# A change to a kernel

A Trainium2 kernel in Tile for eight cores. Each change is traced through the code before it is run; then its result is given, and at the end why.

## The inputs

From the reference program:

~~~python
kernel_name = 'mk_pixart_resid_d1_seqx_r4_7ef65d'
~~~

The reference program's inputs, by name, type and shape, before any split over the cores:

~~~text
x: bfloat16 [16, 128, 256]
ctx_1024: bfloat16 [16, 128, 256]
cond_1024: bfloat16 [16, 256]
L0_xcond_ln1_w: bfloat16 [256]
L0_xcond_ln1_b: bfloat16 [256]
L0_xcond_ln2_w: bfloat16 [256]
L0_xcond_ln2_b: bfloat16 [256]
L0_xcond_Wq: bfloat16 [1024, 256]
L0_xcond_Wkv: bfloat16 [2048, 256]
L0_xcond_Wo: bfloat16 [256, 1024]
L0_ffn_router_DE: bfloat16 [256, 8]
L0_ffn_w1_eDF: bfloat16 [8, 256, 704]
L0_ffn_w3_eDF: bfloat16 [8, 256, 704]
L0_ffn_w2_eFD: bfloat16 [8, 704, 256]
L0_ffn_ws1_DF: bfloat16 [256, 704]
L0_ffn_ws3_DF: bfloat16 [256, 704]
L0_ffn_ws2_FD: bfloat16 [704, 256]
~~~

## The kernel

This version passes the check below.

~~~python
import concourse.bass as bass
import concourse.tile as tile
from concourse import mybir
from concourse.libnrt import PhysicalAddress, get_dma_mask_from_physical, logical_to_physical_core_id
F32 = mybir.dt.float32
F16 = mybir.dt.float16
BF = mybir.dt.bfloat16
U32 = mybir.dt.uint32
I32 = mybir.dt.int32
ALU = mybir.AluOpType
ACT = mybir.ActivationFunctionType
AX = mybir.AxisListType
PSUM = bass.MemoryType.PSUM
ET = mybir.EngineType
B3 = ("core_a", "core_b", "hbm")
NF = 6
FT = 704 - 5 * 128
CAP = 64
def engines_to_root(arm, rank):
    core, root = (logical_to_physical_core_id(arm.logical - arm.logical % 8 + r, arm.node_id_4) for r in (rank, 0))
    return get_dma_mask_from_physical(core, root)
def nrow(c):
    return 128 if c < 5 else FT
def wchunk(w13, d, j, c):
    return w13[:, d, j * 768 + c * 128 : j * 768 + c * 128 + nrow(c)]
def input_shard_spec():
    return {
        "x": (B3, None, None),
        "ctx_1024": (B3, None, None),
        "cond_1024": (B3, None),
    }
def kernel(tc: tile.TileContext, ins: dict, outs: list) -> None:
    nc = tc.nc
    x, ctx, cond = ins["x"], ins["ctx_1024"], ins["cond_1024"]
    out = outs[0]
    with (
        tc.tile_pool(name="w", bufs=1) as wp,
        tc.tile_pool(name="sb", bufs=2) as sb,
        tc.tile_pool(name="s3", bufs=4) as s3,
        tc.tile_pool(name="pb", bufs=4, space=PSUM) as pb,
    ):
        xin = wp.tile([128, 2, 256], BF, name="xin")
        cin = wp.tile([128, 2, 256], BF, name="cin")
        cb = wp.tile([128, 392], BF, name="cb_s")
        cf = wp.tile([128, 136], F32, name="cf_s")
        ci = wp.tile([128, 8 * CAP], F16, name="ci_s")
        pvr = wp.tile([4, 256], BF, name="pvr")
        pvs = wp.tile([2, 256], BF, name="pvs")
        wqT = wp.tile([128, 2, 1024], BF, name="wqT")
        wkvT = wp.tile([128, 2, 2048], BF, name="wkvT")
        woT = wp.tile([128, 8, 256], BF, name="woT")
        rt = wp.tile([128, 2, 8], BF, name="rt")
        pieces = [slice(2, 5, 2), slice(8, 13, 2), slice(6, 15, 8), slice(3, 6, 2), slice(9, 14, 2), slice(7, 16, 8)]
        units = [list(range(16))[p] for p in pieces]
        ev = [wp.tile([128, len(u), 256], BF, name=f"ev{i}") for i, u in enumerate(units)]
        res = [wp.tile([128, 256], BF, name=f"res{b}") for b in range(2)]
        nc.sync.dma_start(out=xin[:], in_=x[:, :, :].rearrange("b p d -> p b d"))
        nc.sync.dma_start(out=cin[:], in_=ctx[:, :, :].rearrange("b p d -> p b d"))
        nc.gpsimd.dma_start(out=pvr[2:4, :], in_=cond[:, :])
        ln = [ins["L0_xcond_" + n][:].rearrange("(o d) -> o d", o=1) for n in ("ln2_w", "ln2_b", "ln1_w", "ln1_b")]
        nc.scalar.dma_start(out=pvr[1:2, :], in_=ln[1])
        nc.gpsimd.dma_start(out=pvr[0:1, :], in_=ln[0])
        diff = wp.tile([128, 128], F32, name="diff")
        nc.gpsimd.iota(diff[:], [[1, 128]], base=0, channel_multiplier=-1, allow_small_or_imprecise_dtypes=True)
        for i in range(2):
            nc.gpsimd.dma_start(out=pvs[i : i + 1, :], in_=ln[2 + i])
        wkv_d = ins["L0_xcond_Wkv"]
        wq_d = ins["L0_xcond_Wq"]
        for g in range(2):
            rows = slice(g * 512, g * 512 + 512)
            nc.sync.dma_start_transpose(out=wqT[:, :, rows], in_=wq_d[rows, :])
            nc.sync.dma_start_transpose(out=wkvT[:, :, rows], in_=wkv_d[rows, :])
        nc.sync.dma_start_transpose(out=wkvT[:, :, 1024:2048], in_=wkv_d[1024:2048, :])
        nc.sync.dma_start_transpose(out=woT[:], in_=ins["L0_xcond_Wo"][:, :])
        identb, ltb, onesb, e64 = cb[:, 0:128], cb[:, 128:256], cb[:, 256:384], cb[:, 384:392]
        identf, iota8 = cf[:, 0:128], cf[:, 128:136]
        vv = nc.vector
        wu = wp.tile([128, 128], BF, name="wu")
        vv.memset(wu[:], 0.0)
        vv.memset(onesb, 1.0)
        mhalf = wp.tile([128, 2], F32, name="mhalf")
        vv.memset(mhalf[:], -0.5)
        va = wp.tile([128, 4, 16, 65], BF, name="va")
        vv.memset(va[:, :, :, 64:65], 1.0)
        W13, W2 = {}, {}
        for e in [8, 0, 1, 2, 3, 4, 5, 6, 7]:
            w13 = wp.tile([128, 2, 1472], BF, name=f"w13_{e}")
            w2 = wp.tile([128, NF, 256], BF, name=f"w2_{e}")
            if e < 8:
                s1, s3_, s2 = ins["L0_ffn_w1_eDF"][e], ins["L0_ffn_w3_eDF"][e], ins["L0_ffn_w2_eFD"][e]
            else:
                s1, s3_, s2 = ins["L0_ffn_ws1_DF"][:, :], ins["L0_ffn_ws3_DF"][:, :], ins["L0_ffn_ws2_FD"][:, :]
            nc.sync.dma_start(out=w13[:, :, 0:704], in_=s1.rearrange("(t p) f -> p t f", p=128))
            nc.sync.dma_start(out=w13[:, :, 768:1472], in_=s3_.rearrange("(t p) f -> p t f", p=128))
            vv.memset(w2[FT:128, 5, :], 0.0)
            if e < 8:
                nc.sync.dma_start(out=w2[:, 0:5, :], in_=s2[0:640, :].rearrange("(t p) d -> p t d", p=128))
                nc.sync.dma_start(out=w2[0:FT, 5, :], in_=s2[640:704, :])
            W13[e], W2[e] = w13, w2
        hss = [wp.tile([128, NF, 128], BF, name=f"hss{b}") for b in range(2)]
        hTs = [wp.tile([128, NF, CAP], BF, name=f"hT{i}") for i in range(4)]
        for t in hss + hTs:
            vv.memset(t[FT:128, 5, :], 0.0)
        rtf = wp.tile([128, 2, 8], F32, name="rtf")
        lnf = wp.tile([128, 2, 4], F32, name="lnf")
        lnc = wp.tile([128, 2, 2], F32, name="lnc")
        lsc = wp.tile([128, 2, 2], F32, name="lsc")
        lbi = wp.tile([128, 2, 2], F32, name="lbi")
        kvT = [wp.tile([128, 2, 256], BF, name=f"kvT{b}") for b in range(2)]
        qT = [wp.tile([128, 8, 128], BF, name=f"qT{b}") for b in range(2)]
        kT = [wp.tile([128, 8, 256], BF, name=f"kT{b}") for b in range(2)]
        x2 = [wp.tile([128, 256], F32, name=f"x2_{b}") for b in range(2)]
        xn = [wp.tile([128, 256], BF, name=f"xn{b}") for b in range(2)]
        xnT = [wp.tile([128, 2, 128], BF, name=f"xnT{b}") for b in range(2)]
        mask = [wp.tile([128, 8], BF, name=f"mask{b}") for b in range(2)]
        Dg = [wp.tile([128, 8 * CAP], BF, name=f"Dg{b}") for b in range(2)]
        DT = [wp.tile([128, 4, 128], BF, name=f"DT{b}") for b in range(2)]
        on = [wp.tile([128, 16, 64], BF, name=f"on{b}") for b in range(2)]
        rcs = wp.tile([128, 32], F32, name="rcs")
        rtc = wp.tile([128, 2, 8], F32, name="rtc")
        vcopy, acopy = vv.tensor_copy, nc.scalar.copy
        wue = wp.tile([128, 1], BF, name="wue")
        def warm(n):
            for i in range(n):
                nc.tensor.matmul(pwu[:], wu[:], wu[:], start=True, stop=True)
        def transp(dst3, srcs, eng):
            p = pb.tile([128, 8, 128], BF, tag="pb", name="tp")
            for i, s in enumerate(srcs):
                nc.tensor.transpose(p[:, i, :], s, identb)
            eng(dst3, p[:, 0 : len(srcs), :])
        def ln_stat(b):
            sts = [s3.tile([128, 6], F32, name=f"st{j}") for j in range(2)]
            return sts, [lambda j=j: vv.bn_stats(sts[j][:], (cin, xin)[j][:, b, :]) for j in range(2)]
        def ln_rstd(sts):
            mv = s3.tile([128, 2, 2], F32, name="mv")
            t = s3.tile([128, 2], F32, name="rst")
            r = s3.tile([128, 2], F32, name="r")
            for j in (1, 0):
                vv.bn_aggr(mv[:, j, :], sts[j][:])
            for j, (mul, add) in ((1, (1.0 + 1e-5, 1e-10)), (0, (1.0, 1e-5))):
                vv.tensor_scalar(t[:, j : j + 1], mv[:, j, 1:2], mul, add, ALU.mult, ALU.add)
            nc.gpsimd.tensor_tensor(r[:], t[:], mhalf[:], ALU.pow)
            return mv, r
        def ln_first():
            mv = s3.tile([128, 2, 2], F32, name="mv")
            t = s3.tile([128, 2], F32, name="rst")
            r = s3.tile([128, 2], F32, name="r")
            for j, src in ((1, xin), (0, cin)):
                st = s3.tile([128, 6], F32, name=f"st{j}")
                vv.bn_stats(st[:], src[:, 0, :])
                vv.bn_aggr(mv[:, j, :], st[:])
                if j:
                    vv.tensor_scalar(t[:, 1:2], mv[:, 1, 1:2], 1.0 + 1e-5, 1e-10, ALU.mult, ALU.add)
                else:
                    vv.tensor_scalar(t[:, 0:1], mv[:, 0, 1:2], 1e-5, None, ALU.add)
                nc.gpsimd.tensor_tensor(r[:, j : j + 1], t[:, j : j + 1], mhalf[:, 0:1], ALU.pow)
            return mv, r
        def ln_norm(b, j, z):
            mv, r = z
            n = s3.tile([128, 256], BF, name="n")
            vv.tensor_scalar(n[:], (cin, xin)[j][:, b, :], mv[:, j, 0:1], r[:, j : j + 1], ALU.subtract, ALU.mult)
            return b, j, n
        def ln_T(z, engs="va"):
            b, j, n = z
            if engs == "vv":
                p = pb.tile([128, 2, 128], BF, tag="pb", name="tpk")
                ps_ = [p[:, d, :] for d in range(2)]
            else:
                ps_ = [pb.tile([128, 128], BF, tag="pb", name=f"tpk{d}")[:] for d in range(2)]
            for d in range(2):
                nc.tensor.transpose(ps_[d], n[:, d * 128 : d * 128 + 128], identb)
            for d in range(2):
                sc = lnc[:, d, 0:1] if j == 0 else lsc[:, b, d : d + 1]
                bi = lnc[:, d, 1:2] if j == 0 else lbi[:, b, d : d + 1]
                dst = kvT[b][:, d, j * 128 : j * 128 + 128]
                if engs[d] == "v":
                    vv.tensor_scalar(dst, ps_[d], sc, bi, ALU.mult, ALU.add)
                else:
                    nc.scalar.activation(dst, ps_[d], ACT.Identity, bias=bi, scale=sc)
        def proj_q(b, u, eng):
            p = pb.tile([128, 4, 128], F32, tag="pb", name="pq")
            for i in range(4):
                t = u * 4 + i
                for d in range(2):
                    nc.tensor.matmul(p[:, i, :], wqT[:, d, t * 128 : t * 128 + 128], kvT[b][:, d, 128:256], start=d == 0, stop=d == 1)
            eng(qT[b][:, u * 4 : u * 4 + 4, :], p[:])
        def proj_k(b, u, eng):
            p = pb.tile([128, 2, 256], F32, tag="pb", name="pk")
            for i in range(2):
                t = u * 2 + i
                for d in range(2):
                    nc.tensor.matmul(p[:, i, :], wkvT[:, d, t * 128 : t * 128 + 128], kvT[b][:, d, :], start=d == 0, stop=d == 1)
            eng(kT[b][:, u * 2 : u * 2 + 2, :], p[:])
        def proj_v(b, j, g, eng):
            p = pb.tile([128, 512], F32, tag="pb", name="pv_")
            for d in range(2):
                nc.tensor.matmul(p[:], kvT[b][:, d, j * 128 : j * 128 + 128], wkvT[:, d, 1024 + g * 512 : 1536 + g * 512], start=d == 0, stop=d == 1)
            eng(va[:, b * 2 + j, g * 8 : g * 8 + 8, 0:64], p[:].rearrange("p (h f) -> p h f", f=64))
        pa_cm = tc.tile_pool(name="pa", bufs=2, space=PSUM)
        pa = pa_cm.__enter__()
        pwu = pa.tile([128, 128], F32, tag="pa", name="pwu")
        PTs = {}
        def S(b, g):
            ps = pa.tile([128, 2, 2, 2, 128], F32, tag="pa", name="ps")
            for i in range(2):
                t = g * 2 + i
                for kt in range(2):
                    for par in range(2):
                        rows = slice(par * 64, par * 64 + 64)
                        nc.tensor.matmul(ps[:, par, i, kt, :], kT[b][rows, t, kt * 128 : kt * 128 + 128], qT[b][rows, t, :], start=True, stop=True)
            PT = s3.tile([128, 2, 2, 2, 128], BF, tag="PT", name="PT")
            nc.scalar.activation(PT[:], ps[:], ACT.Exp, scale=0.125)
            PTs[b, g] = PT
        def AV(b, *gs):
            pos_ = []
            for g in gs:
                PT = PTs.pop((b, g))
                po = pb.tile([128, 4, 65], F32, tag="pb", name="po")
                for h in range(4):
                    for kt in range(2):
                        nc.tensor.matmul(po[:, h, :], PT[:, h % 2, h // 2, kt, :], va[:, b * 2 + kt, g * 4 + h, :], start=kt == 0, stop=kt == 1)
                pos_.append(po)
            rc = [rcs[:, b * 16 + g * 4 : b * 16 + g * 4 + 4].unsqueeze(2) for g in gs]
            for r, po in zip(rc, pos_):
                vv.reciprocal(r, po[:, :, 64:65])
            for r, po, g in zip(rc, pos_, gs):
                vv.tensor_tensor(on[b][:, g * 4 : g * 4 + 4, :], po[:, :, 0:64], r.broadcast_to([128, 4, 64]), ALU.mult)
        ots = {}
        def on_T(b, half, eng=None):
            if half == 0:
                ots[b] = sb.tile([128, 8, 128], BF, tag="ot", name="ot")
            onf = on[b][:].rearrange("p h f -> p (h f)")
            transp(ots[b][:, half * 4 : half * 4 + 4, :], [onf[:, t * 128 : t * 128 + 128] for t in range(half * 4, half * 4 + 4)], eng or vcopy)
        mvs, rs, rhs_ = {}, {}, {}
        def postA(b):
            ot = ots[b]
            pw = pb.tile([128, 256], F32, tag="pb", name="pw")
            for t in range(8):
                nc.tensor.matmul(pw[:], ot[:, t, :], woT[:, t, :], start=t == 0, stop=t == 7)
            vv.tensor_tensor(x2[b][:], pw[:], xin[:, b, :], ALU.add)
        def postStat(b):
            st = s3.tile([128, 6], F32, name="st0")
            vv.bn_stats(st[:], x2[b][:])
            mv = s3.tile([128, 2], F32, name="mv2")
            vv.bn_aggr(mv[:], st[:])
            r = s3.tile([128, 2], F32, name="r")
            t = s3.tile([128, 1], F32, name="rst1")
            vv.tensor_scalar(t[:], mv[:, 1:2], 1e-5, None, ALU.add)
            nc.gpsimd.tensor_tensor(r[:, 0:1], t[:], mhalf[:, 0:1], ALU.pow)
            nc.gpsimd.tensor_scalar(r[:, 1:2], r[:, 0:1], 0.5, None, ALU.mult)
            mvs[b], rs[b] = mv, r
        def postN(b):
            vv.tensor_scalar(xn[b][:], x2[b][:], mvs[b][:, 0:1], rs[b][:, 0:1], ALU.subtract, ALU.mult)
        def postNT(b):
            p = (pb if b else pc_).tile([128, 2, 128], BF, tag="pb" if b else "h", name=f"tpn{b}")
            for d in range(2):
                nc.tensor.transpose(p[:, d, :], xn[b][:, d * 128 : d * 128 + 128], identb)
            nc.scalar.copy(xnT[b][:], p[:])
        xfTs = {}
        def postB(b):
            xfT = sb.tile([128, 2, 128], F32, tag="xfT", name="xfT")
            p = pc_.tile([128, 2, 128], F32, tag="h", name="tpf")
            for d in range(2):
                nc.tensor.transpose(p[:, d, :], x2[b][:, d * 128 : d * 128 + 128], identf)
            acopy(xfT[:], p[:])
            xfTs[b] = xfT
        m8s, ths = {}, {}
        def postC(b):
            xfT = xfTs[b]
            pr = pc_.tile([128, 8], F32, tag="h", name="pr")
            for d in range(2):
                nc.tensor.matmul(pr[:], xfT[:, d, :], rtc[:, d, :], start=d == 0, stop=d == 1)
            m8 = sb.tile([128, 8], F32, name="m8")
            vv.max(m8[:], pr[:])
            vv.tensor_scalar(mask[b][:], pr[:], m8[:, 0:1], None, ALU.is_equal)
            m8s[b] = m8
        def postG(b):
            th = sb.tile([128, 1], F32, name="th")
            nc.scalar.activation(th[:], m8s[b][:, 0:1], ACT.Tanh, scale=rs[b][:, 1:2])
            ths[b] = th
        def postD(b):
            pc = pb.tile([128, 8], F32, tag="pb", name="pc")
            nc.tensor.matmul(pc[:], onesb, e64, start=True, stop=False)
            if b == 1:
                nc.tensor.matmul(pc[:], onesb, mask[0][:], start=False, stop=False)
            nc.tensor.matmul(pc[:], ltb, mask[b][:], start=False, stop=True)
            gt = sb.tile([128, 1], F32, name="gt")
            vv.tensor_scalar(gt[:], ths[b][:], 0.5, 0.5, ALU.mult, ALU.add)
            junk = sb.tile([128, 8], F32, name="junk")
            slot = sb.tile([128, 1], F32, name="slot")
            vv.scalar_tensor_tensor(junk[:], pc[:], 1.0, mask[b][:], ALU.mult, ALU.mult, accum_out=slot[:])
            vv.tensor_scalar(Dg[b][:], ci[:], slot[:], gt[:], ALU.is_equal, ALU.mult)
        def postE(b):
            p = pc_.tile([128, 4, 128], BF, tag="h", name="tpd")
            for q in range(4):
                nc.tensor.transpose(p[:, q, :], Dg[b][:, q * 128 : q * 128 + 128], identb)
            vv.tensor_scalar(DT[b][:], p[:], 0.0, None, ALU.is_gt)
        def up(e, rhs, c0, k, n, dst, late=False):
            m = min(k, 5 - c0) * n
            p1 = pc_.tile([128, 512], F32, tag="h", name="p1")
            p3 = pc_.tile([128, 512], F32, tag="h", name="p3") if m else None
            for j, p in enumerate((p1, p3)):
                for c in range(c0, c0 + k):
                    if c < 5 or j == 0:
                        for d in range(2):
                            w = wchunk(W13[e], d, j, c) if c < 5 else W13[e][:, d, 640:768]
                            nc.tensor.matmul(p[:, (c - c0) * n : (c - c0 + 1) * n], w, rhs(d), start=d == 0, stop=d == 1)
            s = s3.tile([128, 512], BF, tag="s", name="s")
            def silu():
                nc.scalar.activation(s[:, 0 : k * n], p1[:, 0 : k * n], ACT.Silu)
            def mul():
                if m:
                    vv.tensor_tensor(dst[:, 0:m], s[:, 0:m], p3[:, 0:m], ALU.mult)
                if m < k * n:
                    vv.tensor_tensor(dst[0:FT, m : m + n], s[0:FT, m : m + n], p1[FT:128, m : m + n], ALU.mult)
            if late:
                return silu, mul
            silu()
            return mul
        def pair_tails(e):
            nc.gpsimd.tensor_copy(W13[e][:, :, 704:768], W13[e][:, :, 1408:1472])
        def h_shared(b, c0, k, late=False):
            return up(8, lambda d: xnT[b][:, d, :], c0, k, 128, hss[b][:, c0 : c0 + k, :].rearrange("p c t -> p (c t)"), late)
        started = set()
        HALF = slice(0, 128), slice(128, 256)
        def w2_shared(b, cs, col=slice(0, 256), stop=False):
            for c in cs:
                nc.tensor.matmul((acc[b] if b == 0 else acc1[col.start])[:], hss[b][:, c, :], W2[8][:, c, col], start=(b, col.start) not in started, stop=stop and c == cs[-1])
                started.add((b, col.start))
        hts, acc1 = {}, {}
        def h_exp(e):
            hts[e] = hTs[e % 4]
            return up(e, lambda d: xgT[d][:, e * CAP : e * CAP + CAP], 0, NF, CAP, hts[e][:].rearrange("p c t -> p (c t)"))
        ops = {}
        def w2_exp(e):
            q, i = e // 2, e % 2
            if i == 0:
                ops[q] = pb.tile([128, 2, 128], F32, tag="pb", name="oT")
            for d in range(2):
                for c in range(NF):
                    nc.tensor.matmul(ops[q][:, d, i * CAP : i * CAP + CAP], W2[e][:, c, d * 128 : d * 128 + 128], hts[e][:, c, :], start=c == 0, stop=c == NF - 1)
        def oT_copy(q, eng2=None):
            oTs = sb.tile([128, 2, 128], BF, tag="oTs", name="oTs")
            if eng2:
                vcopy(oTs[:, 0, :], ops[q][:, 0, :])
                eng2(oTs[:, 1, :], ops[q][:, 1, :])
            else:
                vcopy(oTs[:], ops[q][:])
            ops[q] = oTs
        def scat(q):
            oTs = ops[q]
            p = pb.tile([128, 2, 128], BF, tag="pb", name="otp")
            for d in range(2):
                nc.tensor.transpose(p[:, d, :], oTs[:, d, :], identb)
            o = s3.tile([128, 256], BF, tag="osc", name="o")
            vcopy(o[:], p[:].rearrange("p d t -> p (d t)"))
            ops[q] = o
        def scat2(q, b, col=slice(0, 256)):
            nc.tensor.matmul((acc[b] if b == 0 else acc1[col.start])[:], DT[b][:, q, :], ops[q][:, col], start=(b, col.start) not in started, stop=b == 0 and q == 3)
            started.add((b, col.start))
        with tc.manual_schedule(engines={ET.PE, ET.Activation, ET.DVE, ET.Pool}):
            nc.scalar.activation(wue[:], wu[:, 0:1], ACT.Exp)
            vv.tensor_scalar(identb, diff[:], 0.0, None, ALU.is_equal)
            z0 = ln_first()
            nc.gpsimd.dma_start(out=rt[:], in_=ins["L0_ffn_router_DE"][:, :].rearrange("(t p) e -> p t e", p=128))
            pvp = pa.tile([128, 2, 4], BF, tag="pa", name="pvp")
            warm(30)
            for d in range(2):
                nc.tensor.transpose(pvp[:, d, :], pvr[:, d * 128 : d * 128 + 128], identb[0:4, 0:4])
            acopy(lnf[:], pvp[:])
            def ln2(b):
                vv.scalar_tensor_tensor(lsc[:, b, :], lnf[:, :, 2 + b], 1.0, lnf[:, :, 0], ALU.add, ALU.mult)
                vv.scalar_tensor_tensor(lbi[:, b, :], lnf[:, :, 2 + b], 1.0, lnf[:, :, 1], ALU.add, ALU.mult)
                vv.tensor_add(lbi[:, b, :], lbi[:, b, :], lnf[:, :, 2 + b])
            nx0 = ln_norm(0, 1, z0)
            st1, stats1 = ln_stat(1)
            stats1[1]()
            ln2(0)
            nc0 = ln_norm(0, 0, z0)
            warm(5)
            ln_T(nx0)
            stats1[0]()
            warm(2)
            pvq = pa.tile([128, 2, 2], BF, tag="pa", name="pvq")
            for d in range(2):
                nc.tensor.transpose(pvq[:, d, :], pvs[:, d * 128 : d * 128 + 128], identb[0:2, 0:2])
            acopy(lnc[:], pvq[:])
            warm(2)
            ln_T(nc0)
            z1 = ln_rstd(st1)
            ln2(1)
            proj_q(0, 0, acopy)
            proj_k(0, 0, vcopy)
            ws2 = ins["L0_ffn_ws2_FD"]
            for c, t in enumerate(ev):
                nc.gpsimd.dma_start(out=W2[8][0 : nrow(c), c, :], in_=ws2[c * 128 : c * 128 + nrow(c), :])
                nc.gpsimd.memset(t[:], 0.0)
            nc.gpsimd.iota(ci[:], [[1, 8 * CAP]], base=0, channel_multiplier=0, allow_small_or_imprecise_dtypes=True)
            nc.gpsimd.tensor_scalar(ltb, diff[:], 0.0, None, ALU.is_gt)
            nc.gpsimd.tensor_scalar(identf, diff[:], 0.0, None, ALU.is_equal)
            nc.gpsimd.iota(iota8, [[1, 8]], base=0, channel_multiplier=0, allow_small_or_imprecise_dtypes=True)
            nc.gpsimd.tensor_scalar(e64, iota8, CAP / 128.0, None, ALU.mult)
            pair_tails(8)
            proj_k(0, 1, acopy)
            proj_q(0, 1, acopy)
            S(0, 0)
            S(0, 1)
            nx1 = ln_norm(1, 1, z1)
            nc1 = ln_norm(1, 0, z1)
            proj_k(0, 2, vcopy)
            ln_T(nx1, "vv")
            proj_k(0, 3, vcopy)
            ln_T(nc1, "vv")
            S(0, 2)
            proj_v(0, 0, 0, acopy)
            proj_v(0, 1, 0, vcopy)
            S(0, 3)
            proj_v(0, 0, 1, acopy)
            proj_v(0, 1, 1, vcopy)
            AV(0, 0, 1)
            proj_q(1, 0, acopy)
            proj_k(1, 0, vcopy)
            AV(0, 2)
            proj_k(1, 1, acopy)
            on_T(0, 0)
            AV(0, 3)
            proj_q(1, 1, acopy)
            prt = pb.tile([128, 8], F32, tag="pb", name="prt")
            for d in range(2):
                nc.tensor.matmul(prt[:], onesb, rt[:, d, :], start=d == 0, stop=d == 1)
            vcopy(rtf[:], rt[:])
            for d in range(2):
                vv.scalar_tensor_tensor(rtc[:, d, :], prt[:], -1.0 / 256, rtf[:, d, :], ALU.mult, ALU.add)
            S(1, 0)
            S(1, 1)
            proj_k(1, 2, vcopy)
            proj_k(1, 3, vcopy)
            on_T(0, 1)
            proj_v(1, 0, 0, acopy)
            S(1, 2)
            S(1, 3)
            pa_cm.__exit__(None, None, None)
            pc_cm = tc.tile_pool(name="pc", bufs=4, space=PSUM)
            pc_ = pc_cm.__enter__()
            postA(0)
            proj_v(1, 1, 0, vcopy)
            postStat(0)
            proj_v(1, 0, 1, acopy)
            proj_v(1, 1, 1, acopy)
            AV(1, 0, 1)
            postB(0)
            postN(0)
            AV(1, 2, 3)
            postC(0)
            postNT(0)
            on_T(1, 0, acopy)
            postG(0)
            nc.scalar.activation(wue[:], wu[:, 0:1], ACT.Silu)
            on_T(1, 1)
            xgT = [wp.tile([128, 8 * CAP], BF, name=f"xgT{d}") for d in range(2)]
            def gather(b):
                for d in range(2):
                    nc.tensor.matmul(pg[d][:], xn[b][:, d * 128 : d * 128 + 128], Dg[b][:], start=b == 0, stop=b == 1)
            m1 = h_shared(0, 0, 2)
            postD(0)
            postA(1)
            postStat(1)
            for e in range(8):
                pair_tails(e)
            m2 = h_shared(0, 2, 2)
            m1()
            postB(1)
            pg = [pb.tile([128, 512], F32, tag="pb", name=f"pg{d}") for d in range(2)]
            gather(0)
            m2()
            postN(1)
            postC(1)
            s3_, m3 = h_shared(0, 4, 2, late=True)
            postG(1)
            s3_()
            postNT(1)
            postD(1)
            m3()
            postE(0)
            acc = [pb.tile([128, 256], F32, tag="pb", name="acc0")]
            w2_shared(0, (0, 1))
            gather(1)
            s1_, m1 = h_shared(1, 0, 2, late=True)
            for c0, c1 in ((0, 128), (128, 512)):
                vcopy(xgT[0][:, c0:c1], pg[0][:, c0:c1])
                acopy(xgT[1][:, c0:c1], pg[1][:, c0:c1])
            s1_()
            m1()
            gd = sb.tile([128, 32], F32, name="gd")
            gcnt = sb.tile([128, 1], F32, name="gcnt")
            gj = sb.tile([128, 32], F32, name="gj")
            gcb = sb.tile([128, 1], BF, name="gcb")
            c9 = sb.tile([128, 9], F32, name="c9")
            tot = sb.tile([128, 1], F32, name="tot")
            n8 = sb.tile([128, 1], F32, name="n8")
            bad = wp.tile([128, 1], I32, name="bad")
            def guard1():
                vv.tensor_scalar(gd[:], rcs[:], 1e-25, None, ALU.is_ge)
                vv.scalar_tensor_tensor(gj[:], rcs[:], 1e25, gd[:], ALU.is_le, ALU.mult, accum_out=gcnt[:])
                vcopy(gcb[:], gcnt[:])
            def guard2():
                pk_ = pb.tile([128, 9], F32, tag="pb", name="pk_")
                for b in range(2):
                    nc.tensor.matmul(pk_[:, 0:8], onesb, mask[b][:], start=b == 0, stop=b == 1)
                nc.tensor.matmul(pk_[:, 8:9], onesb, gcb[:], start=True, stop=True)
                vcopy(c9[:], pk_[:])
            def guard3():
                vv.tensor_reduce(tot[:], c9[:], axis=AX.X, op=ALU.add)
                vv.tensor_scalar(c9[:, 0:8], c9[:, 0:8], float(CAP), None, ALU.is_le)
                vv.tensor_reduce(n8[:], c9[:, 0:8], axis=AX.X, op=ALU.add)
                vv.scalar_tensor_tensor(tot[:], n8[:], 65536.0, tot[:], ALU.mult, ALU.add)
                vv.tensor_scalar(bad[:], tot[:], 8 * 65536.0 + 4352.0, None, ALU.not_equal)
            for q in range(4):
                a, b = 2 * q, 2 * q + 1
                m = h_exp(a)
                if q > 1:
                    scat2(q - 2, 0)
                if q:
                    w2_exp(a - 1)
                m()
                if q:
                    oT_copy(q - 1)
                m = h_exp(b)
                if q == 0:
                    w2_shared(0, (2, 3))
                w2_exp(a)
                m()
                if q:
                    scat(q - 1)
                else:
                    guard1()
                if q == 1:
                    guard2()
                if q == 2:
                    guard3()
            w2_shared(0, (4, 5))
            bv = nc.values_load(bad[0:1, 0:1], min_val=0, max_val=1, skip_runtime_bounds_check_because="is_not_equal writes 0 or 1")
            w2_exp(7)
            oT_copy(3)
            scat2(2, 0)
            postE(1)
            m2 = h_shared(1, 4, 2)
            scat(3)
            m1 = h_shared(1, 2, 2)
            m2()
            scat2(3, 0)
            vv.tensor_tensor(res[0][:], acc[0][:], x2[0][:], ALU.add)
            m1()
        with tc.collective(replica_groups=[list(range(8))], shared_outs=[t[:] for t in ev], sems=len(ev)) as cc:
            def send(arm, b, col):
                rank = arm.logical % 8
                root = logical_to_physical_core_id(arm.logical - rank, arm.node_id_4)
                pa_ = PhysicalAddress.from_phys(root, node_id=arm.node_id_4)
                (i,) = [i for i, u in enumerate(units) if rank * 2 + b in u]
                cc.remote_dma(
                    ev[i][:, units[i].index(rank * 2 + b), col], res[b][:, col], remote_sem=cc.sems[i], pid=pa_.pnc, routing_id=pa_.rid,
                    dma_engine_mask=engines_to_root(arm, rank),
                )
            def sends():
                for arm in tc.SwitchCoreId([ET.Pool], n=128):
                    if arm.logical % 8:
                        send(arm, 0, slice(0, 256))
                        for col in HALF:
                            send(arm, 1, col)
            for arm in tc.SwitchCoreId([ET.Pool], n=128):
                if arm.logical % 8 == 0:
                    cc.wait_entry_barrier(synchronizes=[t[:] for t in ev])
                    for i, u in enumerate(units):
                        n = sum(bin(engines_to_root(arm, k // 2)).count("1") << k % 2 for k in u)
                        cc.wait_inc(cc.sems[i], n, acquire=[ev[i][:]])
            dst = out[:, :, :].rearrange("n p d -> p n d")
            for p, t in zip(pieces, ev):
                nc.sync.dma_start(out=dst[:, p, :], in_=t[:])
            with tc.If(bv, preferred_fallthrough_block=False) as cmp:
                fallback(tc, sb, s3, pc_, pb, xin, qT, kT, va, woT, rtf, iota8, identb, identf, mhalf, W13, W2, x2, xn, xnT, on, res)
                cc.rebase()
                sends()
            with cmp.Else():
                cc.rebase()
                with tc.manual_schedule(engines={ET.PE, ET.Activation, ET.DVE}):
                    for col in HALF:
                        acc1[col.start] = pc_.tile([128, 128], F32, tag="h", name="acc1")
                        for q in range(4):
                            scat2(q, 1, col)
                        w2_shared(1, (0, 1, 4, 5), col)
                    for col in HALF:
                        w2_shared(1, (2, 3), col, stop=True)
                        vv.tensor_tensor(res[1][:, col], acc1[col.start][:], x2[1][:, col], ALU.add)
                sends()
            pc_cm.__exit__(None, None, None)
        for b in range(2):
            nc.gpsimd.dma_start(out=dst[:, b, :], in_=res[b][:])
def fallback(tc, sb, s3, pc_, pb, xin, qT, kT, va, woT, rtf, iota8, identb, identf, mhalf, W13, W2, x2, xn, xnT, on, res):
    nc = tc.nc
    vv = nc.vector
    gm = [sb.tile([128, 8], F32, name=f"f_gm{b}") for b in range(2)]
    for b in range(2):
        for g in range(4):
            ps = [pc_.tile([128, 2, 256], F32, tag="h", name=f"f_ps{par}") for par in range(2)]
            for i in range(2):
                for par in range(2):
                    t = g * 2 + i
                    rows = slice(par * 64, par * 64 + 64)
                    nc.tensor.matmul(ps[par][:, i, :], qT[b][rows, t, :], kT[b][rows, t, :], start=True, stop=True)
            nm = sb.tile([128, 2, 2], F32, name="f_nm")
            for par in range(2):
                vv.tensor_reduce(nm[:, par, :], ps[par][:], axis=AX.X, op=ALU.max)
            nm2 = sb.tile([128, 2, 2], F32, name="f_nm2")
            vv.tensor_scalar(nm2[:], nm[:], -0.125, None, ALU.mult)
            P = s3.tile([128, 4, 256], BF, tag="PT", name="f_P")
            for i in range(2):
                for par in range(2):
                    nc.scalar.activation(P[:, i * 2 + par, :], ps[par][:, i, :], ACT.Exp, bias=nm2[:, par, i : i + 1], scale=0.125)
            pt = pb.tile([128, 8, 128], BF, tag="pb", name="f_pt")
            for h in range(4):
                for kt in range(2):
                    nc.tensor.transpose(pt[:, h * 2 + kt, :], P[:, h, kt * 128 : kt * 128 + 128], identb)
            PT = s3.tile([128, 8, 128], BF, tag="PT", name="f_PT")
            vv.tensor_copy(PT[:], pt[:])
            po = pb.tile([128, 4, 65], F32, tag="pb", name="f_po")
            for h in range(4):
                for kt in range(2):
                    nc.tensor.matmul(po[:, h, :], PT[:, h * 2 + kt, :], va[:, b * 2 + kt, g * 4 + h, :], start=kt == 0, stop=kt == 1)
            rc = sb.tile([128, 4, 1], F32, name="f_rc")
            vv.reciprocal(rc[:], po[:, :, 64:65])
            vv.tensor_tensor(on[b][:, g * 4 : g * 4 + 4, :], po[:, :, 0:64], rc[:].broadcast_to([128, 4, 64]), ALU.mult)
        onf = on[b][:].rearrange("p h f -> p (h f)")
        p = pb.tile([128, 8, 128], BF, tag="pb", name="f_tp")
        for t in range(8):
            nc.tensor.transpose(p[:, t, :], onf[:, t * 128 : t * 128 + 128], identb)
        ot = sb.tile([128, 8, 128], BF, tag="ot", name="f_ot")
        vv.tensor_copy(ot[:], p[:])
        pw = pb.tile([128, 256], F32, tag="pb", name="f_pw")
        for t in range(8):
            nc.tensor.matmul(pw[:], ot[:, t, :], woT[:, t, :], start=t == 0, stop=t == 7)
        vv.tensor_tensor(x2[b][:], pw[:], xin[:, b, :], ALU.add)
        st = sb.tile([128, 6], F32, name="f_st")
        vv.bn_stats(st[:], x2[b][:])
        mv = sb.tile([128, 2], F32, name="f_mv")
        vv.bn_aggr(mv[:], st[:])
        t_ = sb.tile([128, 1], F32, name="f_t")
        r = sb.tile([128, 1], F32, name="f_r")
        vv.tensor_scalar(t_[:], mv[:, 1:2], 1e-5, None, ALU.add)
        nc.gpsimd.tensor_tensor(r[:], t_[:], mhalf[:, 0:1], ALU.pow)
        xf = sb.tile([128, 256], F32, tag="xf", name="f_xf")
        vv.tensor_scalar(xf[:], x2[b][:], mv[:, 0:1], r[:], ALU.subtract, ALU.mult)
        vv.tensor_copy(xn[b][:], xf[:])
        p = pb.tile([128, 2, 128], F32, tag="pb", name="f_tpf")
        for d in range(2):
            nc.tensor.transpose(p[:, d, :], xf[:, d * 128 : d * 128 + 128], identf)
        xfT = sb.tile([128, 2, 128], F32, tag="xfT", name="f_xfT")
        vv.tensor_copy(xfT[:], p[:])
        vv.tensor_copy(xnT[b][:], p[:])
        pr = pb.tile([128, 8], F32, tag="pb", name="f_pr")
        for d in range(2):
            nc.tensor.matmul(pr[:], xfT[:, d, :], rtf[:, d, :], start=d == 0, stop=d == 1)
        m8 = sb.tile([128, 8], F32, name="f_m8")
        vv.max(m8[:], pr[:])
        ix = sb.tile([128, 8], U32, name="f_ix")
        vv.max_index(ix[:], m8[:], pr[:])
        ixf = sb.tile([128, 1], F32, name="f_ixf")
        vv.tensor_copy(ixf[:], ix[:, 0:1])
        th = sb.tile([128, 1], F32, name="f_th")
        nc.scalar.activation(th[:], m8[:, 0:1], ACT.Tanh, scale=0.5)
        gt = sb.tile([128, 1], F32, name="f_gt")
        vv.tensor_scalar(gt[:], th[:], 0.5, 0.5, ALU.mult, ALU.add)
        vv.tensor_scalar(gm[b][:], iota8, ixf[:], gt[:], ALU.is_equal, ALU.mult)
    for e in [8] + list(range(8)):
        for b in range(2):
            if e == 8:
                xg = xnT[b]
            else:
                g_ = sb.tile([128, 256], BF, tag="o", name="f_g")
                vv.tensor_scalar(g_[:], xn[b][:], gm[b][:, e : e + 1], None, ALU.mult)
                p = pb.tile([128, 2, 128], BF, tag="pb", name="f_tpg")
                for d in range(2):
                    nc.tensor.transpose(p[:, d, :], g_[:, d * 128 : d * 128 + 128], identb)
                xg = sb.tile([128, 2, 128], BF, tag="oTs", name="f_xg")
                vv.tensor_copy(xg[:], p[:])
            hT = sb.tile([128, NF, 128], BF, tag="hTs", name="f_hT")
            for c0, k in ((0, 4), (4, 2)):
                ph = [pc_.tile([128, 512], F32, tag="h", name=f"f_ph{j}") for j in range(2)]
                s = s3.tile([128, 512], BF, tag="s", name="f_s")
                for c in range(c0, c0 + k):
                    n, cs = nrow(c), slice((c - c0) * 128, (c - c0 + 1) * 128)
                    for j in range(2):
                        for d in range(2):
                            nc.tensor.matmul(ph[j][0:n, cs], wchunk(W13[e], d, j, c), xg[:, d, :], start=d == 0, stop=d == 1)
                    nc.scalar.activation(s[0:n, cs], ph[0][0:n, cs], ACT.Silu)
                    vv.tensor_tensor(hT[0:n, c, :], s[0:n, cs], ph[1][0:n, cs], ALU.mult)
            pf = pb.tile([128, 256], F32, tag="pb", name="f_pf")
            for c in range(NF):
                nc.tensor.matmul(pf[:], hT[0 : nrow(c), c, :], W2[e][0 : nrow(c), c, :], start=c == 0, stop=c == NF - 1)
            vv.tensor_add(x2[b][:], x2[b][:], pf[:])
    for b in range(2):
        vv.tensor_copy(res[b][:], x2[b][:])
~~~

## The check

Each version is built for the chip and then run in the instruction-level simulator with its race detector on. The run must end, and the outputs must be finite and agree with the reference within bounds. A version can fail by a data race, a semaphore race, a deadlock, NaN or inf, wrong values, a read of memory that it has not written, or a refusal by the build. The simulator fills memory that was never written with NaN and refuses most reads of bytes that still belong to an earlier tile. Tile gives a tile its slot at its first write; tiles of one tag take their slots in the order in which the code first writes them, while other ready work may be reordered; a deadlock over slots is found when the kernel is built.

## Change 1, to the kernel above

~~~diff
--- before.py
+++ after.py
@@ -12,13 +12,15 @@
 AX = mybir.AxisListType
 PSUM = bass.MemoryType.PSUM
 ET = mybir.EngineType
-B3 = ("core_a", "core_b", "hbm")
+B3 = ("core_b", "core_a", "hbm")
 NF = 6
 FT = 704 - 5 * 128
 CAP = 64
 def engines_to_root(arm, rank):
     core, root = (logical_to_physical_core_id(arm.logical - arm.logical % 8 + r, arm.node_id_4) for r in (rank, 0))
     return get_dma_mask_from_physical(core, root)
+def shard(rank):
+    return 4 * (rank >> 1 & 1) + 2 * (rank >> 2) + (rank & 1)
 def nrow(c):
     return 128 if c < 5 else FT
 def wchunk(w13, d, j, c):
@@ -50,7 +52,7 @@
         wkvT = wp.tile([128, 2, 2048], BF, name="wkvT")
         woT = wp.tile([128, 8, 256], BF, name="woT")
         rt = wp.tile([128, 2, 8], BF, name="rt")
-        pieces = [slice(2, 5, 2), slice(8, 13, 2), slice(6, 15, 8), slice(3, 6, 2), slice(9, 14, 2), slice(7, 16, 8)]
+        pieces = [slice(2, 10, 2), slice(10, 16, 2), slice(3, 11, 2), slice(11, 16, 2)]
         units = [list(range(16))[p] for p in pieces]
         ev = [wp.tile([128, len(u), 256], BF, name=f"ev{i}") for i, u in enumerate(units)]
         res = [wp.tile([128, 256], BF, name=f"res{b}") for b in range(2)]
@@ -392,9 +394,12 @@
             proj_q(0, 0, acopy)
             proj_k(0, 0, vcopy)
             ws2 = ins["L0_ffn_ws2_FD"]
-            for c, t in enumerate(ev):
+            for c in range(NF):
                 nc.gpsimd.dma_start(out=W2[8][0 : nrow(c), c, :], in_=ws2[c * 128 : c * 128 + nrow(c), :])
-                nc.gpsimd.memset(t[:], 0.0)
+                if c < 4:
+                    nc.gpsimd.memset(ev[c][:, 0:2, :], 0.0)
+            for t in ev:
+                nc.gpsimd.memset(t[:, 2:, :], 0.0)
             nc.gpsimd.iota(ci[:], [[1, 8 * CAP]], base=0, channel_multiplier=0, allow_small_or_imprecise_dtypes=True)
             nc.gpsimd.tensor_scalar(ltb, diff[:], 0.0, None, ALU.is_gt)
             nc.gpsimd.tensor_scalar(identf, diff[:], 0.0, None, ALU.is_equal)
@@ -556,9 +561,10 @@
                 rank = arm.logical % 8
                 root = logical_to_physical_core_id(arm.logical - rank, arm.node_id_4)
                 pa_ = PhysicalAddress.from_phys(root, node_id=arm.node_id_4)
-                (i,) = [i for i, u in enumerate(units) if rank * 2 + b in u]
+                n = shard(rank) * 2 + b
+                (i,) = [i for i, u in enumerate(units) if n in u]
                 cc.remote_dma(
-                    ev[i][:, units[i].index(rank * 2 + b), col], res[b][:, col], remote_sem=cc.sems[i], pid=pa_.pnc, routing_id=pa_.rid,
+                    ev[i][:, units[i].index(n), col], res[b][:, col], remote_sem=cc.sems[i], pid=pa_.pnc, routing_id=pa_.rid,
                     dma_engine_mask=engines_to_root(arm, rank),
                 )
             def sends():
@@ -571,7 +577,7 @@
                 if arm.logical % 8 == 0:
                     cc.wait_entry_barrier(synchronizes=[t[:] for t in ev])
                     for i, u in enumerate(units):
-                        n = sum(bin(engines_to_root(arm, k // 2)).count("1") << k % 2 for k in u)
+                        n = sum(bin(engines_to_root(arm, r)).count("1") << b for r in range(1, 8) for b in range(2) if shard(r) * 2 + b in u)
                         cc.wait_inc(cc.sems[i], n, acquire=[ev[i][:]])
             dst = out[:, :, :].rearrange("n p d -> p n d")
             for p, t in zip(pieces, ev):
~~~

### Trace

Step 1. The hunks in order.
- `B3` swaps its first two axis names. It governs dim 0 of `x`, `ctx_1024` and `cond_1024`. A new helper `shard(rank)` is added.
- `pieces` goes from six slices to four, so `units`, `ev` and `sems=len(ev)` shrink to four.
- The Pool loop over `ev` becomes a loop over `range(NF)` with partial memsets, followed by a second loop for the remaining rows.
- `send` looks up its piece and slot by `n = shard(rank) * 2 + b`.
- The root's wait count sums over ranks and `b` whose shard unit lies in the piece.

Step 2. Do the pieces cover the output? `slice(2, 10, 2)` gives 2,4,6,8. `slice(10, 16, 2)` gives 10,12,14. `slice(3, 11, 2)` gives 3,5,7,9. `slice(11, 16, 2)` gives 11,13,15. Together they make 2..15, each once. Units 0 and 1 are written by `nc.gpsimd.dma_start(out=dst[:, b, :], in_=res[b][:])`, which needs the root to hold shard 0. `shard(0)` = 0, so it does. No slice exceeds 16.

Step 3. Space. The old lengths were 2,3,2,2,3,2 = 14 rows of 256 bf16, or 7168 bytes per partition. The new ones are 4,3,4,3 = 14 rows, also 7168 bytes. SBUF does not grow.

Step 4. Does `shard` match the permuted axes? With the old order ("core_a", "core_b", "hbm"), the passing code placed rank r at units 2r and 2r+1, so the shard index was the rank. With the first name as the major axis and each axis of size 2, rank = 4a + 2b + h. The new order gives 4b + 2a + h. In the helper, `rank >> 1 & 1` parses as `(rank >> 1) & 1` = b, `rank >> 2` = a, and `rank & 1` = h, so the result is 4b + 2a + h. Values for ranks 0..7: 0, 1, 4, 5, 2, 3, 6, 7. This is a bijection that matches the spec. The code that expands the spec is not printed. A first-name-minor reading would give another permutation, and that is the residual doubt.

Step 5. Does anything else assume that rank equals batch position? `x`, `ctx` and `cond` share `B3`, so the three stay aligned on each core. Weights are not sharded. Routing, capacity and guards use only the core's own two batches, and each pair stays together as units 2s and 2s+1. `engines_to_root(arm, rank)` and `root` still go from the logical rank to physical cores, which is right for routes. Nothing remains on the old mapping.

Step 6. The sends, by hand.
- Rank 1: shard 1, units 2 and 3. Unit 2 is `ev[0]` slot 0 and unit 3 is `ev[2]` slot 0.
- Rank 2: shard 4, units 8 and 9. They are `ev[0]` slot 3 and `ev[2]` slot 3.
- Rank 4: shard 2, units 4 and 5. They are `ev[0]` slot 1 and `ev[2]` slot 1.
- Rank 7: shard 7, units 14 and 15. They are `ev[1]` slot 2 and `ev[3]` slot 2.

The one-element unpacking `(i,) = [...]` finds exactly one piece each time, because no unit repeats. Rank 0 sends nothing. The slots go out through `dst[:, p, :]` in the same order as `units[i]`, so slot 3 of `ev[0]` reaches unit 8, which holds shard 4's first batch.

Step 7. Semaphore counts. Batch 0 is one DMA of all columns. Batch 1 is two DMAs over `HALF`, both on the same semaphore. The wait adds `bin(mask).count("1") << b`, hence the popcount once for b=0 and twice for b=1. Where the old expression used `k % 2`, `b` is now that same parity, since k = 2·shard + b.
- `ev[0]`: units 2,4,6,8 come from ranks 1,4,5,2, each counted once.
- `ev[1]`: units 10,12,14 come from ranks 3,6,7 (shards 5,6,7), once each.
- `ev[2]`: units 3,5,7,9 come from ranks 1,4,5,2, doubled.
- `ev[3]`: units 11,13,15 come from ranks 3,6,7, doubled.

The mask counted on the root for rank r comes from `arm.logical - arm.logical % 8 + r`, the same core pair the sender names. Had the count still used `k // 2`, unit 8 would take rank 4's mask instead of rank 2's; the new expression filters by `shard(r)`, so it does not. Every wait equals the full total of its semaphore, so no subset of increments can satisfy it. That agrees with the rule on the Trainium skill's page "DMA: Bandwidth & Descriptors" that only the full count means all data landed.

Step 8. Are all `ev` bytes written before reads and remote writes? For c = 0..3 the loop writes `ev[c][:, 0:2, :]`. The second loop writes `t[:, 2:, :]`: rows 2,3 of `ev[0]` and `ev[2]`, row 2 of `ev[1]` and `ev[3]`. Every row is zeroed, and no slice is empty since the shortest length is 3. On non-root cores the `nc.sync.dma_start(out=dst[:, p, :], in_=t[:])` reads therefore find written zeros. Could a late local memset overwrite a remote row on the root? The opening of `tc.collective` names all four tiles whole in `shared_outs=[t[:] for t in ev]`, and both memset loops stand earlier in program order. Naming them whole there covers the second loop's memsets too.

Step 9. Are the shared expert's w2 loads intact? The old loop ran c = 0..5 because `ev` had six tiles. The new one runs `range(NF)` = 0..5, with `nrow(5)` = 64. Rows 64..127 of chunk 5 come from the existing memset. `if c < 4` keeps `ev[c]` in range. A missing chunk would have been the danger of shortening `ev`; `range(NF)` prevents it.

Step 10. Neighbours on Pool. The eight memsets write bf16 SBUF, legal for GpSimd, to disjoint rows. The next instructions, `iota(ci...)` and the masks, read none of them. Each `ev` tile is the only one of its tag and no PSUM slot is touched, so slot order within a tag does not change and no new cycle appears.

Step 11. Is an output DMA released before its data? Each piece's read follows `cc.wait_inc(cc.sems[i], n, acquire=[ev[i][:]])` with its own semaphore and tile. Grouping more ranks per piece only delays the release. All halves of odd units in `ev[2]` and `ev[3]` are in the doubled counts.

Step 12. Weighing. No fault was found in coverage, counts, initialisation or space. The riskiest new access is the remote write into `ev[i][:, units[i].index(n), col]` under the permuted numbering. It is closed by `n = shard(rank) * 2 + b` together with the wait filtered by `shard(r) * 2 + b in u`. The remaining doubt is the unseen axis-order convention; if it differed, the failure would be wrong values. The forecast is a pass.

Verdict before the run: it passes the check (chance of passing: 90 in 100).

### Result

The version passed the check.

## Why change 1 passed

A near version read memory that it had not written, or went out of bounds:

~~~text
concourse.bass_interp.WorkerFailure: Worker process crashed during simulation: 1 (exit code 1), 2 (exit code 1), 3 (exit code 1), 4 (exit code 1), 5 (exit code 1), 6 (exit code 1), 7 (exit code 1), 8 (exit code 1)
Worker 1 raised RuntimeError: Attempt to read data for sbuf tensor w2_8_146 (id: 28) accessed memory that's uninitialized
(The other workers' errors are in this exception's `raised`, and on stderr.)
~~~

From that version to this one:

~~~diff
--- before.py
+++ after.py
@@ -395,7 +395,10 @@
             proj_k(0, 0, vcopy)
             ws2 = ins["L0_ffn_ws2_FD"]
-            for c, t in enumerate(ev):
+            for c in range(NF):
                 nc.gpsimd.dma_start(out=W2[8][0 : nrow(c), c, :], in_=ws2[c * 128 : c * 128 + nrow(c), :])
-                nc.gpsimd.memset(t[:], 0.0)
+                if c < 4:
+                    nc.gpsimd.memset(ev[c][:, 0:2, :], 0.0)
+            for t in ev:
+                nc.gpsimd.memset(t[:, 2:, :], 0.0)
             nc.gpsimd.iota(ci[:], [[1, 8 * CAP]], base=0, channel_multiplier=0, allow_small_or_imprecise_dtypes=True)
             nc.gpsimd.tensor_scalar(ltb, diff[:], 0.0, None, ALU.is_gt)
~~~

The likeliest break was the Pool loop that fed two jobs from one list. It loaded the shared expert's six w2 chunks while it zeroed the tiles of `ev`. `pieces` now has four slices, so `ev` has four tiles, and `for c, t in enumerate(ev)` would load only chunks 0 to 3. Chunk 4 of `W2[8]` would then have no writer, and chunk 5 would have only its zeroed rows 64 to 127. `w2_shared(0, (4, 5))` reads both.

The near version kept that loop. Its message names tensor `w2_8_146` as uninitialized; the chunk is not named, but chunk 4 is likely the first one read. `for c in range(NF)` restores chunks 0 to 5. The two memset groups still cover every row: `[:, 0:2, :]` on four tiles, then `[:, 2:, :]` on each. The rule that decides the case comes from the message: memory that a matmul reads, as `w2_shared` reads these chunks, must be written before it is read.

The renumbering holds because `shard(r)` gives 0, 1, 4, 5, 2, 3, 6, 7, and the same unit number selects both the remote slot and the wait count. `cc.wait_inc` only declares a total, but the root's later `dst[:, p, :]` read waits for it through `acquire=[ev[i][:]]`.

The trace in hindsight. The forecast was right. Step 9 decided it: it names a missing chunk as the danger of shortening `ev` and closes it with `range(NF)`, which is what the near run confirms. Recounted: 14 rows of 512 bytes are 7168; eight memsets; units 2 to 15 once each; ranks 1, 4, 5, 2 for `ev[0]` and 3, 6, 7 for `ev[1]`. Step 4 rested on the unprinted expansion of the axis names and took the first name as major. The pass with matching values settles that doubt in its favour in the simulator; no run on a chip is shown.

To carry over. When a change shortens a list whose length also drives a loop with a second job, recount that second job's iterations against everything read later, here the six w2 chunks.
